# A change to a kernel

A Trainium2 kernel in Tile for eight cores. Each change is traced through the code before it is run; then its result is given, and at the end why.

## The inputs

From the reference program:

~~~python
kernel_name = 'mk_recurrent_d1_jaxref_r8_79795c'
~~~

The reference program's inputs, by name, type and shape, before any split over the cores:

~~~text
L0_attn_X: bfloat16 [8, 512, 128]
L0_attn_W_KQV: bfloat16 [384, 128]
L0_attn_W_O: bfloat16 [128, 128]
L0_ffn_norm_scale: bfloat16 [128]
L0_ffn_gate_w: bfloat16 [128, 8]
L0_ffn_gate_b: bfloat16 [8]
L0_ffn_mlp1_w: bfloat16 [8, 128, 512]
L0_ffn_mlp1_b: bfloat16 [8, 512]
L0_ffn_mlp2_w: bfloat16 [8, 256, 128]
L0_ffn_mlp2_b: bfloat16 [8, 128]
~~~

## The kernel

This version passes the check below.

~~~python
from contextlib import ExitStack
import numpy as np
import ml_dtypes
import concourse.bass as bass
from concourse import libnrt, mybir
BF = mybir.dt.bfloat16
F32 = mybir.dt.float32
ACT = mybir.ActivationFunctionType
ALU = mybir.AluOpType
ENG = mybir.EngineType
NH, DH, S, D, E = 16, 8, 512, 128, 8
ALPHA, LIMIT, EPS = 1.702, 7.0, 1e-5
SILU_CAP = ALPHA * LIMIT / (1.0 + float(np.exp(-ALPHA * LIMIT)))
def input_shard_spec():
    return {"L0_attn_X": (("core_a", "core_b", "hbm"), None, None)}
def _tables():
    bf = ml_dtypes.bfloat16
    p = np.arange(128)
    inv = 1.0 / 10000.0 ** (2.0 * ((p % DH) // 2) / DH)
    ang = inv[:, None] * np.arange(S)[None, :]
    sgn = np.where(p % 2 == 0, -1.0, 1.0)[:, None]
    rot = np.concatenate([np.cos(ang), sgn * np.sin(ang)], axis=1).astype(bf)
    qpos = (2 * np.arange(64)[None, :] + np.arange(2)[:, None]).reshape(1, 128)
    causal = np.where(qpos < p[:, None], -1e30, 0.0)
    idm = np.concatenate([np.eye(128), np.eye(128)[p ^ 1], causal], axis=1).astype(bf)
    iota = np.tile(np.arange(8, dtype=np.float32), (128, 1))
    hm = ((p[:, None] // DH) % 4 == np.arange(4)[None, :]).astype(np.float32)
    return rot, idm, np.concatenate([iota, hm], axis=1).astype(np.float32)
def bview(t, offset, dims):
    a = t[:] if not isinstance(t, bass.AP) else t
    return bass.AP(a.tensor, a.offset + offset, [list(a.ap[0])] + [list(d) for d in dims])
def kernel(tc, ins, outs):
    nc = tc.nc
    X = ins["L0_attn_X"]
    out = outs[0]
    rot_np, idm_np, io_np = _tables()
    rot_d = nc.inline_tensor(rot_np, name="tab_rot")
    idm_d = nc.inline_tensor(idm_np, name="tab_idm")
    io_d = nc.inline_tensor(io_np, name="tab_io")
    wt_d = nc.dram_tensor("wt_scratch", [8, S], BF)
    with (
        tc.sbuf_pool(name="sb", bufs=1) as sb,
        tc.sbuf_pool(name="wk", bufs=3) as wk,
        tc.psum_pool(name="ps", bufs=2) as ps,
        ExitStack() as late,
        tc.manual_schedule(engines={ENG.PE, ENG.Activation, ENG.DVE, ENG.Pool}),
    ):
        x = sb.tile([128, 4, D], BF, name="x")
        nc.sync.dma_start(out=x[:].rearrange("p (h j) d -> p h (j d)", h=2),
                          in_=X[0].rearrange("(h p j) d -> p h (j d)", h=2, j=2))
        idt = sb.tile([128, 384], BF, name="idt")
        nc.scalar.dma_start(out=idt[:], in_=idm_d[:, :])
        ident = idt[:, 0:128]
        nsc = sb.tile([128, 1], BF, name="nsc")
        nc.gpsimd.dma_start(out=nsc[:], in_=ins["L0_ffn_norm_scale"][:].unsqueeze(1))
        gw = sb.tile([128, E], BF, name="gw")
        nc.gpsimd.dma_start(out=gw[:], in_=ins["L0_ffn_gate_w"][:, :])
        b1 = sb.tile([128, E, 4], BF, name="b1")
        nc.gpsimd.dma_start(out=b1[:], in_=ins["L0_ffn_mlp1_b"][:, :].rearrange("e (p k) -> p e k", k=4))
        gb = sb.tile([128, E], BF, name="gb")
        nc.gpsimd.dma_start(out=gb[:], in_=ins["L0_ffn_gate_b"][:].partition_broadcast(128))
        io = sb.tile([128, 12], F32, name="io")
        nc.gpsimd.dma_start(out=io[:], in_=io_d[:, :])
        b2r = sb.tile([8, D], BF, name="b2r")
        nc.gpsimd.dma_start(out=b2r[:], in_=ins["L0_ffn_mlp2_b"][:, :])
        w1 = sb.tile([128, E, 512], BF, name="w1")
        def load_w1(e0, e1):
            nc.sync.dma_start(out=w1[:, e0:e1, :], in_=ins["L0_ffn_mlp1_w"][e0:e1].rearrange("e d f -> d e f"))
        wkqv = sb.tile([128, 3, D], BF, name="wkqv")
        nc.sync.dma_start(out=wkqv[:], in_=ins["L0_attn_W_KQV"][:, :].rearrange("(c e) d -> e c d", e=128))
        load_w1(0, 2)
        wo = sb.tile([128, D], BF, name="wo")
        nc.sync.dma_start(out=wo[:], in_=ins["L0_attn_W_O"][:, :])
        rot = sb.tile([128, 2 * S], BF, name="rot")
        nc.sync.dma_start(out=rot[:], in_=rot_d[:, :])
        C, Sn = rot[:, 0:S], rot[:, S:2 * S]
        load_w1(2, 5)
        load_w1(5, 8)
        w2 = sb.tile([128, E, 2, D], BF, name="w2")
        nc.sync.dma_start(out=w2[:], in_=ins["L0_ffn_mlp2_w"][:, :, :].rearrange("e (p c) d -> p e c d", c=2))
        warm = sb.tile([128, 1], F32, name="warm")
        nc.vector.memset(warm[:], 1.0)
        nc.scalar.activation(warm[:], warm[:], ACT.Sqrt)
        dummy = sb.tile([128, S], BF, name="dummy")
        nc.vector.memset(dummy[:], 0.0)
        every = sb.tile([128, 2, 8, 2 * D], BF, name="every")
        nc.vector.memset(every[:], 0.0)
        wpad = sb.tile([128, 4, 128], BF, name="wpad")
        nc.gpsimd.memset(wpad[:], 0.0)
        NPZ = 8
        pzs = [sb.tile([128, 4, 256], BF, name=f"pz{i}") for i in range(NPZ)]
        b2p = sb.tile([128, D], BF, name="b2p")
        st = sb.tile([128, 4, 6], F32, name="st")
        mv = sb.tile([128, 4, 2], F32, name="mv")
        for t in range(4):
            nc.vector.bn_stats(st[:, t, :], x[:, t, :])
        for t in range(4):
            nc.vector.bn_aggr(mv[:, t, :], st[:, t, :])
        mean, var = mv[:, :, 0], mv[:, :, 1]
        ve = sb.tile([128, 2, 4], F32, name="ve")
        s8 = sb.tile([128, 2, 4], F32, name="s8")
        r8 = sb.tile([128, 2, 4], F32, name="r8")
        nm1 = sb.tile([128, 4], F32, name="nm1")
        nc.vector.tensor_scalar(ve[:, 0, :], var, EPS, None, ALU.add)
        nc.vector.tensor_scalar(ve[:, 1, :], var, 1.0 + EPS, EPS * EPS, ALU.mult, ALU.add)
        nc.scalar.activation(s8[:], ve[:], ACT.Sqrt)
        nc.scalar.activation(warm[:], warm[:], ACT.Silu)
        ns32 = sb.tile([128, 1], F32, name="ns32")
        nc.scalar.copy(ns32[:], nsc[:])
        nc.vector.reciprocal(r8[:], s8[:])
        r1 = r8[:, 0, :]
        nc.vector.scalar_tensor_tensor(nm1[:], mean, -1.0, r1, ALU.mult, ALU.mult)
        xn = sb.tile([128, 4, D], BF, name="xn")
        zt = sb.tile([128, 4, D], BF, name="zt")
        for t in range(4):
            nc.vector.tensor_scalar(zt[:, t, :], x[:, t, :], mv[:, t, 0:1], r8[:, 1, t:t + 1], ALU.subtract, ALU.mult)
        for t in range(4):
            nc.scalar.activation(xn[:, t, :], x[:, t, :], ACT.Identity, scale=r1[:, t:t + 1], bias=nm1[:, t:t + 1])
        b1g = sb.tile([128, E, 2], F32, name="b1g")
        b1l = sb.tile([128, E, 2], F32, name="b1l")
        b1v = b1[:].rearrange("p e (c two) -> p e c two", two=2)
        nc.scalar.mul(b1g[:], b1v[:, :, :, 0], ALPHA)
        tT = sb.tile([128, S], BF, name="tT")
        xnT = sb.tile([128, S], BF, name="xnT")
        wT = sb.tile([128, 6, 128], BF, name="wT")
        wTp = sb.tile([128, S], BF, name="wTp")
        wB = sb.tile([128, E, S], BF, name="wB")
        sl = sb.tile([128, E, 2, S], BF, name="sl")
        kr = sb.tile([128, S], BF, name="kr")
        qr = sb.tile([128, S], BF, name="qr")
        vx = sb.tile([128, 4, NH, DH + 1], BF, name="vx")
        qm = sb.tile([128, 4, S], BF, name="qm")
        kmh = sb.tile([128, 4, S], BF, name="kmh")
        def w1s(e, c, lin):
            return bview(w1, e * 512 + 2 * c + lin, [[4, 128]])
        gts = {}
        def glu_mm(e):
            g = gts[e] = ps.tile([128, 2, S], F32, tag="s", name="g")
            for c in range(2):
                nc.tensor.matmul(g[:, c, :], lhsT=w1s(e, c, 0), rhs=tT[:], start=True, stop=True)
        def silu(e):
            for c in range(2):
                nc.scalar.activation(sl[:, e, c, :], gts[e][:, c, :], ACT.Silu, scale=ALPHA, bias=b1g[:, e, c:c + 1])
        def silu_gate(e):
            glu_mm(e)
            silu(e)
        with tc.psum_pool(name="pm", bufs=4) as pm:
            def mtile(shape, dt=F32):
                return pm.tile(shape, dt, tag="m", name="m")
            pt = mtile([128, S])
            for _ in range(10):
                nc.tensor.matmul(pt[:], lhsT=dummy[:, 0:128], rhs=dummy[:], start=True, stop=True)
            pa = mtile([128, 4, 128])
            for c in range(2):
                nc.tensor.matmul(pa[:, 2 * c:2 * c + 2, :], lhsT=wkqv[:, c, :], rhs=idt[:, 0:256], start=True, stop=True)
            pb_ = mtile([128, 2, 128], BF)
            nc.tensor.transpose(pb_[:, 0, :], wkqv[:, 2, :], ident)
            nc.tensor.transpose(pb_[:, 1, :], wo[:], ident)
            nc.gpsimd.tensor_scalar(b1l[:], b1v[:, :, :, 1], 1.0, None, ALU.add)
            nc.gpsimd.memset(vx[:], 1.0)
            nc.gpsimd.memset(qm[:], 0.0)
            nc.gpsimd.memset(b2p[:], 0.0)
            nc.gpsimd.tensor_scalar(b2p[0:8, :], b2r[:], ALPHA, None, ALU.mult)
            for pz in pzs:
                nc.gpsimd.memset(pz[:, :, 0:64], 0.0)
            pt = mtile([128, S], BF)
            for t in range(4):
                nc.tensor.transpose(pt[:, t * 128:(t + 1) * 128], zt[:, t, :], ident)
            nc.vector.tensor_scalar(tT[:], pt[:], ns32[:], None, ALU.mult)
            nc.vector.tensor_copy(wT[:, 0:4, :], pa[:])
            nc.vector.tensor_copy(wT[:, 4:6, :], pb_[:])
            lg_p = mtile([128, 4, E])
            for t in range(4):
                nc.tensor.matmul(lg_p[:, t, :], lhsT=tT[:, t * 128:(t + 1) * 128], rhs=gw[:], start=True, stop=True)
            glu_mm(0)
            glu_mm(1)
            silu(0)
            lg = sb.tile([128, 4, E], F32, name="lg")
            nc.vector.tensor_tensor(lg[:], lg_p[:], gb[:].unsqueeze(1).to_broadcast([128, 4, E]), ALU.add)
            mx = sb.tile([128, 4, 8], F32, name="mx")
            mi = sb.tile([128, 4, 8], mybir.dt.uint32, name="mi")
            mif = sb.tile([128, 4, 8], F32, name="mif")
            for t in range(4):
                nc.vector.max(mx[:, t, :], lg[:, t, :])
            for t in range(4):
                nc.vector.max_index(mi[:, t, :], mx[:, t, :], lg[:, t, :])
            dv = sb.tile([128, 4], F32, name="dv")
            pk = sb.tile([128, 2, 4], F32, name="pk")
            nc.vector.tensor_tensor(dv[:], mx[:, :, 0], mx[:, :, 1], ALU.subtract)
            nc.vector.tensor_copy(mif[:], mi[:])
            th = sb.tile([128, 4], F32, name="th")
            nc.scalar.activation(th[:], dv[:], ACT.Tanh, scale=0.5)
            silu(1)
            pt = mtile([128, S])
            for t in range(4):
                nc.tensor.matmul(bview(pt, (t // 2) * 256 + t % 2, [[2, 128]]), lhsT=xn[:, t, :], rhs=ident,
                                 start=True, stop=True, skip_group_check=True)
            nc.vector.tensor_copy(xnT[:], pt[:])
            iob = io[:, 0:8].unsqueeze(1).to_broadcast([128, 4, 8])
            eqs = [sb.tile([128, 4, 8], F32, name=f"eq{k}") for k in range(2)]
            for k in range(2):
                nc.vector.tensor_tensor(eqs[k][:], iob, mif[:, :, k:k + 1].to_broadcast([128, 4, 8]), ALU.is_equal)
            for k in range(2):
                nc.vector.tensor_scalar(pk[:, k, :], th[:], (0.5 - k) / ALPHA, 0.5 / ALPHA, ALU.mult, ALU.add)
            for k in range(2):
                nc.vector.tensor_tensor(eqs[k][:], eqs[k][:], pk[:, k, :].unsqueeze(2).to_broadcast([128, 4, 8]), ALU.mult)
            nc.vector.tensor_tensor(wpad[:, :, 0:8], eqs[0][:], eqs[1][:], ALU.add)
            def rot_mm(ci):
                p1 = mtile([128, S])
                nc.tensor.matmul(p1[:], lhsT=wT[:, 2 * ci, :], rhs=xnT[:], start=True, stop=True)
                p2 = mtile([128, S])
                nc.tensor.matmul(p2[:], lhsT=wT[:, 2 * ci + 1, :], rhs=xnT[:], start=True, stop=True)
                return p1, p2
            def rot_mul(ps12):
                t1 = wk.tile([128, S], BF, name="rp1")
                nc.vector.tensor_tensor(t1[:], ps12[0][:], C, ALU.mult)
                t2 = wk.tile([128, S], BF, name="rp2")
                nc.vector.tensor_tensor(t2[:], ps12[1][:], Sn, ALU.mult)
                return t1, t2
            def kmask(eng, j):
                eng.tensor_scalar(kmh[:, j, :], kr[:], io[:, 8 + j:9 + j], None, ALU.mult)
            kps = rot_mm(0)
            glu_mm(2)
            silu(2)
            qps = rot_mm(1)
            kt = rot_mul(kps)
            nc.gpsimd.tensor_tensor(kr[:], kt[0][:], kt[1][:], ALU.add)
            pt = mtile([128, S], BF)
            for t in range(4):
                nc.tensor.transpose(pt[:, t * 128:(t + 1) * 128], wpad[:, t, :], ident)
            nc.vector.tensor_copy(wTp[:], pt[:])
            nc.sync.dma_start(out=wt_d[:, :], in_=wTp[0:8, :])
            nc.sync.dma_start(out=wB[:, 0:2, :], in_=wt_d[0:2, :].partition_broadcast(128))
            nc.sync.dma_start(out=wB[:, 2:8, :], in_=wt_d[2:8, :].partition_broadcast(128))
            silu_gate(3)
            qt = rot_mul(qps)
            nc.gpsimd.tensor_tensor(qr[:], qt[0][:], qt[1][:], ALU.add)
            kmask(nc.vector, 0)
            for g in range(4):
                nc.gpsimd.tensor_copy(qm[32 * g:32 * g + 32, g, :], qr[32 * g:32 * g + 32, :])
            kmask(nc.gpsimd, 1)
            pv = mtile([128, 4, D])
            for t in range(4):
                nc.tensor.matmul(pv[:, t, :], lhsT=xnT[:, t * 128:(t + 1) * 128], rhs=wT[:, 4, :], start=True, stop=True)
            silu_gate(4)
            silu_gate(5)
            nc.scalar.copy(vx[:, :, :, 0:DH], pv[:].rearrange("p t (h d) -> p t h d", d=DH))
        pl = late.enter_context(tc.psum_pool(name="pl", bufs=2, reuse_waits="tile"))
        py = late.enter_context(tc.psum_pool(name="py", bufs=1, reuse_waits="tile"))
        y_p = py.tile([128, 4, D], F32, tag="y", name="y_p")
        mine = sb.tile([128, 4, D], BF, name="mine")
        att = sb.tile([128, 4, D], BF, name="att")
        gate = sb.tile([128, 4, D], F32, name="gate")
        z = sb.tile([128, 4, D], F32, name="z")
        tz = sb.tile([128, 4, D], F32, name="tz")
        rsc = float(DH) ** -0.5
        lcs, scs, acts, pbs, sps, ops = {}, {}, {}, {}, {}, {}
        def ltile(shape, dt=F32):
            return pl.tile(shape, dt, tag="l", name="l")
        def lin(e):
            lc = wk.tile([128, 2, S], BF, name="lc")
            for c in range(2):
                l = ltile([128, S])
                nc.tensor.matmul(l[:], lhsT=w1s(e, c, 1), rhs=tT[:], start=True, stop=True)
                nc.vector.tensor_tensor(lc[:, c, :], l[:], b1l[:, e, c:c + 1].to_broadcast([128, S]), ALU.add)
            lcs[e] = lc
        def glu(e):
            lc = lcs[e]
            sc = wk.tile([128, 2, S], BF, name="sc")
            nc.vector.tensor_scalar(sc[:], sl[:, e], SILU_CAP, None, ALU.min)
            nc.vector.tensor_scalar(lc[:], lc[:], LIMIT + 1.0, 1.0 - LIMIT, ALU.min, ALU.max)
            nc.vector.tensor_tensor(sc[:], sc[:], wB[:, e, :].unsqueeze(1).to_broadcast([128, 2, S]), ALU.mult)
            scs[e] = sc
        def product(e, eng):
            act = wk.tile([128, 2, S], BF, name="act")
            eng.tensor_tensor(act[:], lcs[e][:], scs[e][:], ALU.mult)
            acts[e] = act
        def second(e):
            act = acts[e]
            for t in (2, 3, 0, 1):
                for c in range(2):
                    nc.tensor.matmul(y_p[:, t, :], lhsT=act[:, c, t * 128:(t + 1) * 128], rhs=w2[:, e, c, :],
                                     start=(e == 0 and t == 2 and c == 0), stop=(e == E - 1 and c == 1),
                                     skip_group_check=True)
        def second_bias():
            for t in range(4):
                nc.tensor.matmul(y_p[:, t, :], lhsT=wTp[:, t * 128:(t + 1) * 128], rhs=b2p[:], start=False, stop=False,
                                 skip_group_check=True)
        def ffn_gate(half):
            r = slice(2 * half, 2 * half + 2)
            nc.vector.tensor_tensor(z[:, r, :], y_p[:, r, :], xn[:, r, :], ALU.add)
            nc.scalar.activation(tz[:, r, :], z[:, r, :], ACT.Tanh, scale=0.5)
        def ffn_gate2(half):
            r = slice(2 * half, 2 * half + 2)
            nc.vector.scalar_tensor_tensor(gate[:, r, :], tz[:, r, :], 1.0, z[:, r, :], ALU.add, ALU.mult)
        def heads(u):
            j, g = u // 2, 2 * (u % 2)
            return (4 * g + j, 4 * g + 4 + j)
        def scores(u, half, diag, mask_on_pe):
            sp = ps.tile([128, 2, S], F32, tag="s", name="sp")
            def mm(hh, h, kb, p0, n, off, jst, start):
                nc.tensor.matmul(bview(sp, hh * S + off, [[jst, 2], [1, n]]),
                                 lhsT=kmh[:, h % 4, kb * 128:(kb + 1) * 128],
                                 rhs=bview(qm, (h // 4) * S + 256 * half + 2 * p0, [[1, 2], [2, n]]),
                                 start=start, stop=True, skip_group_check=True)
            for hh, h in enumerate(heads(u)):
                if diag:
                    mm(hh, h, 2 * half, 0, 128, 128, 256, True)
                    mm(hh, h, 2 * half + 1, 64, 64, 64, 256, False)
                    if mask_on_pe:
                        nc.tensor.matmul(bview(sp, hh * S + 64, [[64, 2], [256, 2], [1, 64]]), lhsT=ident,
                                         rhs=bview(idt, 256, [[0, 2], [64, 2], [1, 64]]),
                                         start=False, stop=True, skip_group_check=True)
                else:
                    mm(hh, h, 0, 0, 128, 0, 128, True)
                    mm(hh, h, 1, 0, 128, 256, 128, False)
            if diag:
                pb = pzs[npz[0] % NPZ]
                npz[0] += 1
                nc.scalar.activation(pb[:, :, 64:256], bview(sp, 64, [[256, 4], [1, 192]]), ACT.Exp, scale=rsc)
            else:
                pb = wk.tile([128, 2, S], BF, name="pb", bufs=4)
                nc.scalar.activation(pb[:], sp[:], ACT.Exp, scale=rsc)
            pbs[u, half, diag] = pb
        npz = [0]
        def pool_mask(u, half):
            v = bview(pbs[u, half, True], 64, [[512, 2], [256, 2], [64, 2], [1, 64]])
            nc.gpsimd.affine_select(out=v, in_=v, pattern=[[0, 2], [1, 2], [0, 2], [2, 64]], base=0,
                                    channel_multiplier=-1, compare_op=ALU.is_ge, fill=0.0)
        def values(u, half, diag):
            first = half not in ops
            if first:
                ops[half] = py.tile([128, 2, NH, DH + 1], F32, tag="o", name="o_p")
            o_p, pb = ops[half], pbs[u, half, diag]
            for hh, h in enumerate(heads(u)):
                st = first and hh == 0
                for j in range(2):
                    if diag:
                        blocks = [(2 * half, 256 * j + 128), (2 * half + 1, 256 * j)]
                    else:
                        blocks = [(0, 128 * j), (1, 256 + 128 * j)]
                    for i, (kb, off) in enumerate(blocks):
                        nc.tensor.matmul(o_p[:, j, h, :], lhsT=bview(pb, hh * S + off, [[1, 128]]),
                                         rhs=vx[:, kb, h, :], start=st, stop=False,
                                         skip_group_check=True)
                        st = False
        sums = {}
        def out_norm(half):
            o_p = ops[half]
            rc = wk.tile([128, 2, NH], F32, name="rc")
            nc.vector.reciprocal(rc[:], o_p[:, :, :, DH])
            a = att[:, 2 * half:2 * half + 2, :].rearrange("p t (h d) -> p t h d", d=DH)
            for t in range(2):
                nc.vector.tensor_tensor(a[:, t], o_p[:, t, :, 0:DH],
                                        rc[:, t, :].unsqueeze(2).to_broadcast([128, NH, DH]), ALU.mult)
        def out_proj(half):
            at_p = ltile([128, 2, 128], BF)
            for t in range(2):
                nc.tensor.transpose(at_p[:, t, :], att[:, 2 * half + t, :], ident)
            aT = wk.tile([128, 2, 128], BF, name="aT")
            nc.vector.tensor_copy(aT[:], at_p[:])
            s_p = ltile([128, 2, D])
            for t in range(2):
                nc.tensor.matmul(s_p[:, t, :], lhsT=aT[:, t, :], rhs=wT[:, 5, :], start=True, stop=True)
            sums[half] = s_p
        def out_gate(half):
            r = slice(2 * half, 2 * half + 2)
            sg = wk.tile([128, 2, D], F32, name="sg")
            nc.vector.tensor_tensor(sg[:], sums[half][:], gate[:, r, :], ALU.mult)
            nc.vector.scalar_tensor_tensor(mine[:, r, :], sg[:], 0.5, x[:, r, :], ALU.mult, ALU.add)
        ev = []
        def at(t, fn, *a):
            ev.append((t, len(ev), fn, a))
        T0 = 12.7
        for e in range(6, E):
            at(12.2 + 1.15 * (e - 5), silu_gate, e)
        at(16.6, kmask, nc.gpsimd, 2)
        at(19.5, kmask, nc.gpsimd, 3)
        d = T0
        for e in range(E):
            on_dve = e in (0, 6, 7)
            at(d - 0.3, lin, e)
            at(d + 1.2, glu, e)
            d += 2.37
            at(d, product, e, nc.vector if on_dve else nc.gpsimd)
            at(d + (1.8 if on_dve else 4.4), second, e)
            d += 0.6 if on_dve else 0
        at(24, second_bias)
        units = []
        for u in range(8):
            units += [(u, 1, True, 0.70), (u, 1, False, 0.905)]
        units += [(u, 0, True, 0.70) for u in range(8)]
        t = 18.0
        for i, (u, half, diag, dur) in enumerate(units):
            on_pool = diag and (u < 6 if half else u < 4)
            at(t - 0.9, scores, u, half, diag, not on_pool)
            if on_pool:
                at(t + dur, pool_mask, u, half)
            at(t + dur + (3.2 if on_pool else 0.4), values, u, half, diag)
            t += dur
            if i == 15:
                at(t + 0.6, out_norm, 1)
                at(t + 2.5, out_proj, 1)
        t_moe = d + 2.4
        at(t + 0.6, out_norm, 0)
        at(t_moe - 0.01, ffn_gate, 1)
        at(t_moe, ffn_gate, 0)
        at(t + 0.61, out_proj, 0)
        at(t_moe + 0.9, ffn_gate2, 1)
        at(t_moe + 1.0, ffn_gate2, 0)
        at(t_moe + 1.1, out_gate, 1)
        at(t + 1.4, out_gate, 0)
        for _, _, fn, a in sorted(ev, key=lambda r: r[:2]):
            fn(*a)
        outv = out[:, :, :].rearrange("b (h p j) d -> p h b (j d)", h=2, j=2)
        with tc.collective(replica_groups=[list(range(8))], shared_outs=[every[:]], sems=2) as cc:
            for half in (1, 0):
                sem = cc.sems[half]
                part = mine[:, 2 * half:2 * half + 2, :].rearrange("p j d -> p (j d)")
                for arm in tc.SwitchCoreId([ENG.Pool], n=128):
                    rank = arm.logical % 8
                    phys = [libnrt.logical_to_physical_core_id(arm.logical - rank + r, 0) for r in range(8)]
                    masks = [libnrt.get_dma_mask_from_physical(p, phys[0]) for p in phys]
                    if rank:
                        cc.remote_dma(every[:, half, rank, :], part, remote_sem=sem,
                                      pid=phys[0] % 8, routing_id=arm.pa.rid, dma_engine_mask=masks[rank])
                    else:
                        cc.wait_entry_barrier(synchronizes=[])
                        cc.wait_inc(sem, sum(bin(m).count("1") for m in masks[1:]), acquire=[every[:, half, 1:8, :]])
                nc.sync.dma_start(out=outv[:, half, 0, :], in_=part)
                nc.sync.dma_start(out=outv[:, half, 1:8, :], in_=every[:, half, 1:8, :])
~~~

## The check

Each version is built for the chip and then run in the instruction-level simulator with its race detector on. The run must end, and the outputs must be finite and agree with the reference within bounds. A version can fail by a data race, a semaphore race, a deadlock, NaN or inf, wrong values, a read of memory that it has not written, or a refusal by the build. The simulator fills memory that was never written with NaN and refuses most reads of bytes that still belong to an earlier tile. Tile gives a tile its slot at its first write; tiles of one tag take their slots in the order in which the code first writes them, while other ready work may be reordered; a deadlock over slots is found when the kernel is built. The race detector takes semaphore waits and drains, with what follows from them, as order. Queue order serves between TensorE's matmuls and transposes, except in the row-tile case below; on another engine it does not order a compute instruction's write after an earlier compute instruction's read, whatever the distance. It also counts as data races, when nothing orders them, two engines on one PSUM bank and 32-partition quadrant, reads included; two matmuls from different row tiles of one tiling mode into one bank and quadrant; and two Pool instructions in which different Q7 cores both read or both write the same 16 partitions, the cores being counted from each operand's start partition. A wait on an engine's compute instruction covers its earlier compute instructions. Most reads of SBUF or PSUM bytes last written under another tensor's name are refused, padding included.

## Change 1, to the kernel above

~~~diff
--- before.py
+++ after.py
@@ -60,7 +60,7 @@
         gb = sb.tile([128, E], BF, name="gb")
         nc.gpsimd.dma_start(out=gb[:], in_=ins["L0_ffn_gate_b"][:].partition_broadcast(128))
         io = sb.tile([128, 12], F32, name="io")
-        nc.gpsimd.dma_start(out=io[:], in_=io_d[:, :])
+        nc.scalar.dma_start(out=io[:], in_=io_d[:, :])
         b2r = sb.tile([8, D], BF, name="b2r")
         nc.gpsimd.dma_start(out=b2r[:], in_=ins["L0_ffn_mlp2_b"][:, :])
         w1 = sb.tile([128, E, 512], BF, name="w1")
@@ -144,6 +144,13 @@
         def silu_gate(e):
             glu_mm(e)
             silu(e)
+        lcs = {}
+        def lin(e, tile_of):
+            lc = lcs[e] = wk.tile([128, 2, S], BF, name="lc")
+            for c in range(2):
+                l = tile_of([128, S])
+                nc.tensor.matmul(l[:], lhsT=w1s(e, c, 1), rhs=tT[:], start=True, stop=True)
+                nc.vector.tensor_tensor(lc[:, c, :], l[:], b1l[:, e, c:c + 1].to_broadcast([128, S]), ALU.add)
         with tc.psum_pool(name="pm", bufs=4) as pm:
             def mtile(shape, dt=F32):
                 return pm.tile(shape, dt, tag="m", name="m")
@@ -211,20 +218,17 @@
                 p2 = mtile([128, S])
                 nc.tensor.matmul(p2[:], lhsT=wT[:, 2 * ci + 1, :], rhs=xnT[:], start=True, stop=True)
                 return p1, p2
-            def rot_mul(ps12):
-                t1 = wk.tile([128, S], BF, name="rp1")
-                nc.vector.tensor_tensor(t1[:], ps12[0][:], C, ALU.mult)
-                t2 = wk.tile([128, S], BF, name="rp2")
-                nc.vector.tensor_tensor(t2[:], ps12[1][:], Sn, ALU.mult)
-                return t1, t2
+            def rot_mul(ps12, i):
+                t = wk.tile([128, S], BF, name=f"rp{i}")
+                nc.vector.tensor_tensor(t[:], ps12[i][:], (C, Sn)[i], ALU.mult)
+                return t
             def kmask(eng, j):
                 eng.tensor_scalar(kmh[:, j, :], kr[:], io[:, 8 + j:9 + j], None, ALU.mult)
             kps = rot_mm(0)
-            glu_mm(2)
-            silu(2)
+            silu_gate(2)
             qps = rot_mm(1)
-            kt = rot_mul(kps)
-            nc.gpsimd.tensor_tensor(kr[:], kt[0][:], kt[1][:], ALU.add)
+            silu_gate(3)
+            t1 = rot_mul(kps, 0)
             pt = mtile([128, S], BF)
             for t in range(4):
                 nc.tensor.transpose(pt[:, t * 128:(t + 1) * 128], wpad[:, t, :], ident)
@@ -232,9 +236,11 @@
             nc.sync.dma_start(out=wt_d[:, :], in_=wTp[0:8, :])
             nc.sync.dma_start(out=wB[:, 0:2, :], in_=wt_d[0:2, :].partition_broadcast(128))
             nc.sync.dma_start(out=wB[:, 2:8, :], in_=wt_d[2:8, :].partition_broadcast(128))
-            silu_gate(3)
-            qt = rot_mul(qps)
-            nc.gpsimd.tensor_tensor(qr[:], qt[0][:], qt[1][:], ALU.add)
+            t2 = rot_mul(kps, 1)
+            nc.gpsimd.tensor_tensor(kr[:], t1[:], t2[:], ALU.add)
+            t1 = rot_mul(qps, 0)
+            t2 = rot_mul(qps, 1)
+            nc.gpsimd.tensor_tensor(qr[:], t1[:], t2[:], ALU.add)
             kmask(nc.vector, 0)
             for g in range(4):
                 nc.gpsimd.tensor_copy(qm[32 * g:32 * g + 32, g, :], qr[32 * g:32 * g + 32, :])
@@ -242,7 +248,9 @@
             pv = mtile([128, 4, D])
             for t in range(4):
                 nc.tensor.matmul(pv[:, t, :], lhsT=xnT[:, t * 128:(t + 1) * 128], rhs=wT[:, 4, :], start=True, stop=True)
+            lin(0, mtile)
             silu_gate(4)
+            lin(1, mtile)
             silu_gate(5)
             nc.scalar.copy(vx[:, :, :, 0:DH], pv[:].rearrange("p t (h d) -> p t h d", d=DH))
         pl = late.enter_context(tc.psum_pool(name="pl", bufs=2, reuse_waits="tile"))
@@ -254,16 +262,9 @@
         z = sb.tile([128, 4, D], F32, name="z")
         tz = sb.tile([128, 4, D], F32, name="tz")
         rsc = float(DH) ** -0.5
-        lcs, scs, acts, pbs, sps, ops = {}, {}, {}, {}, {}, {}
+        scs, acts, pbs, ops = {}, {}, {}, {}
         def ltile(shape, dt=F32):
             return pl.tile(shape, dt, tag="l", name="l")
-        def lin(e):
-            lc = wk.tile([128, 2, S], BF, name="lc")
-            for c in range(2):
-                l = ltile([128, S])
-                nc.tensor.matmul(l[:], lhsT=w1s(e, c, 1), rhs=tT[:], start=True, stop=True)
-                nc.vector.tensor_tensor(lc[:, c, :], l[:], b1l[:, e, c:c + 1].to_broadcast([128, S]), ALU.add)
-            lcs[e] = lc
         def glu(e):
             lc = lcs[e]
             sc = wk.tile([128, 2, S], BF, name="sc")
@@ -371,44 +372,44 @@
         ev = []
         def at(t, fn, *a):
             ev.append((t, len(ev), fn, a))
-        T0 = 12.7
         for e in range(6, E):
             at(12.2 + 1.15 * (e - 5), silu_gate, e)
-        at(16.6, kmask, nc.gpsimd, 2)
-        at(19.5, kmask, nc.gpsimd, 3)
-        d = T0
+        at(17.0, kmask, nc.gpsimd, 2)
+        at(20.0, kmask, nc.gpsimd, 3)
+        d = 15.2
         for e in range(E):
             on_dve = e in (0, 6, 7)
-            at(d - 0.3, lin, e)
-            at(d + 1.2, glu, e)
-            d += 2.37
-            at(d, product, e, nc.vector if on_dve else nc.gpsimd)
-            at(d + (1.8 if on_dve else 4.4), second, e)
-            d += 0.6 if on_dve else 0
+            at(d, glu, e)
+            at(d + 1.3, product, e, nc.vector if on_dve else nc.gpsimd)
+            at(d + (3.4 if on_dve else 6.0), second, e)
+            d += 1.9 if on_dve else 1.3
+            if e + 2 < E:
+                at(d - 0.5, lin, e + 2, ltile)
+                d += 1.25
         at(24, second_bias)
         units = []
         for u in range(8):
-            units += [(u, 1, True, 0.70), (u, 1, False, 0.905)]
-        units += [(u, 0, True, 0.70) for u in range(8)]
-        t = 18.0
+            units += [(u, 1, True, 0.72), (u, 1, False, 0.93)]
+        units += [(u, 0, True, 0.72) for u in range(8)]
+        t = 19.6
         for i, (u, half, diag, dur) in enumerate(units):
-            on_pool = diag and (u < 6 if half else u < 4)
+            on_pool = diag and u < 6
             at(t - 0.9, scores, u, half, diag, not on_pool)
             if on_pool:
                 at(t + dur, pool_mask, u, half)
-            at(t + dur + (3.2 if on_pool else 0.4), values, u, half, diag)
+            at(t + dur + (3.0 if on_pool else 0.4), values, u, half, diag)
             t += dur
             if i == 15:
                 at(t + 0.6, out_norm, 1)
                 at(t + 2.5, out_proj, 1)
-        t_moe = d + 2.4
-        at(t + 0.6, out_norm, 0)
-        at(t_moe - 0.01, ffn_gate, 1)
-        at(t_moe, ffn_gate, 0)
-        at(t + 0.61, out_proj, 0)
+        t_moe = d + 2.2
+        at(t_moe, ffn_gate, 1)
+        at(t_moe + 0.01, ffn_gate, 0)
         at(t_moe + 0.9, ffn_gate2, 1)
         at(t_moe + 1.0, ffn_gate2, 0)
         at(t_moe + 1.1, out_gate, 1)
+        at(t + 0.6, out_norm, 0)
+        at(t + 0.61, out_proj, 0)
         at(t + 1.4, out_gate, 0)
         for _, _, fn, a in sorted(ev, key=lambda r: r[:2]):
             fn(*a)
~~~

### Trace

1. The diff, hunk by hunk.
 - `io` is loaded from the `nc.scalar` queue instead of the `nc.gpsimd` queue.
 - `lcs` and `lin(e, tile_of)` move ahead of the `pm` pool. `lin` draws its PSUM tile from the caller: tag "m" (4 bufs) or tag "l" (2 bufs).
 - `rot_mul` handles one half per call. Its tiles are now `rp0`, `rp1` (3 bufs each).
 - `silu_gate(2)` replaces its two calls. `silu_gate(3)` moves up, and the four rotation multiplies are split around the `wTp` transpose.
 - `lin(0, mtile)` and `lin(1, mtile)` go between `pv` and `silu_gate(4)`/`(5)`.
 - The old `lin`, `sps` and `T0` go.
 - The event times change, and `on_pool` becomes `u < 6` for both halves. The delay of pool-masked values goes from 3.2 to 3.0, and the tail is reordered.

2. `io` load. The readers are `iob` and `kmask`, later instructions on DVE and Pool. The Trainium skill allows ACT to issue a plain DMA by HWDGE. There is no cast: `io_d` and `io` are both float32. Tile supplies the wait on the load. Closed.

3. Names. `lin` uses `w1s`, `tT` and `b1l`. `b1l` is written by `nc.gpsimd.tensor_scalar(b1l[:], ...)` inside the `pm` block, before `lin(0, mtile)`. `lcs` exists before its first use, and the later line `scs, acts, pbs, ops = {}, {}, {}, {}` does not rebind it. `T0` and `sps` have no printed use left. The `t` inside `rot_mul` is local. Closed.

4. Tag "m", in first-write order: 1 warm-up `pt`, 2 `pa`, 3 `pb_`, 4 `zt` transposes, 5 `lg_p`, 6 `xn` transposes, 7-8 `kps`, 9-10 `qps`, 11 `wpad` transposes, 12 `pv`, 13-14 `lin(0)`, 15-16 `lin(1)`. Does tile 11 find a slot while 7-10 are held? `t1 = rot_mul(kps, 0)` stands before it and is the only reader of tile 7, so one slot is free. Tile 12 follows `rot_mul(kps, 1)` and both `qps` multiplies, so it finds room.

5. Does tile 16 need the slot of `pv`? The reader of `pv` is `nc.scalar.copy(vx...)`, placed after `silu_gate(5)`. Under a strict rotation tile 16 would wait for that copy. On ACT the copy stands behind `silu(5)`, which needs `glu_mm(5)`, which is behind tile 16's matmul on PE: a cycle. However, Tile takes slots from a free pool, and tiles 13 and 14 end with the DVE adds of `lin(0)`, traced earlier. With `pv` and tile 15 held, two slots can come free. No cycle by that rule; a small residual doubt remains about the slot choice.

6. Expert events. `d` starts at 15.2.
 - e=0: `glu` 15.2, `product` 16.5 on DVE, `second` 18.6, `lin(2)` 16.6.
 - e=1: `glu` 18.35, `product` 19.65, `second` 24.35, `lin(3)` 19.15.
 - e=2: `glu` 20.9, `product` 22.2, `second` 26.9, `lin(4)` 21.7.
 - e=3: `glu` 23.45, `product` 24.75, `second` 29.45, `lin(5)` 24.25.
 - e=4: `glu` 26.0, `product` 27.3, `second` 32.0, `lin(6)` 26.8.
 - e=5: `glu` 28.55, `product` 29.85, `second` 34.55, `lin(7)` 29.35.
 - e=6: `glu` 31.1, `product` 32.4, `second` 34.5.
 - e=7: `glu` 33.0, `product` 34.3, `second` 36.4. `d` ends at 34.9.
 
 The `lc` tag has 3 slots: `lin(3)` at 19.15 follows `product(0)` at 16.5, `lin(4)` at 21.7 follows `product(1)` at 19.65, and `lin(7)` at 29.35 follows `product(4)` at 27.3. The `act` tag: `product(4)` at 27.3 follows `second(1)` at 24.35, and `product(7)` at 34.3 follows `second(4)` at 32.0. Both close.

7. `y_p` accumulation. `second(0)` at 18.6 carries the only `start=True`, and `second_bias` at 24 follows it. `second(6)` precedes `second(5)`, but neither starts a group. `second(7)` at 36.4 precedes `ffn_gate` at `t_moe` = 37.1. Closed.

8. Attention, half 1. `t` starts at 19.6 and each pair takes 1.65. For u=5 the diagonal unit starts at 27.85, with values at 27.85 + 0.72 + 3.0 = 31.57. The last off-diagonal values, u=7, come at 32.8 + 0.4 = 33.2. `out_norm(1)` is at 33.4, after all of them. The first write of `ops[0]` comes later than 33.4, so the single "o" slot can pass on. Closed. `kmask` 2 and 3, at 17.0 and 20.0, precede the scores of u=4 (25.3) and u=6.

9. Attention, half 0. `t` starts at 32.8, with steps of 0.72, and ends at 38.56. With `on_pool = diag and u < 6`, values come at `t + 0.72 + 3.0`:
 - u=0: 36.52
 - u=3: 34.96 + 3.72 = 38.68
 - u=4: 35.68 + 3.72 = 39.40
 - u=5: 36.40 + 3.72 = 40.12
 - u=6: 37.12 + 0.72 + 0.4 = 38.24
 - u=7: 38.96

 Does `at(t + 0.6, out_norm, 0)` come after all of these? It stands at 38.56 + 0.6 = 39.16, before u=4 and u=5. In the earlier version `u < 4` put u=4 and u=5 on the short path; its last pool-masked unit, u=3, had values at 32.94 + 3.9 = 36.84, before `out_norm(0)` at 37.04. The change keeps the long delay for two more units without moving the normalisation.

10. Does the trace order follow those numbers? `sorted(ev, key=lambda r: r[:2])` then `fn(*a)` emits in time order, so `out_norm(0)` is traced before `values(4, 0, True)` and `values(5, 0, True)`. Tile derives dependencies from this order; a later write becomes a write-after-read, not a producer.

11. What does `out_norm(0)` read? `nc.vector.reciprocal(rc[:], o_p[:, :, :, DH])` covers 16 heads. `heads(4)` is (2, 6) and `heads(5)` is (10, 14). Each head's 9 columns are written only by its own `values` matmuls. The `start=True` on the first head clears written-bits over the bank, not data, by the Trainium skill, so it supplies no values. Those four heads are unwritten in this tile.

12. The physical bytes: tag "o" has `bufs=1`, so `ops[0]` sits where `ops[1]` was. Columns of heads 2, 6, 10 and 14 still belong to the half-1 tile. The read is of another tile's data, refused by the simulator. It needs no particular timing.

13. Remaining places. `pl`: `out_proj(1)` at 35.3 holds `s_p` until `out_gate(1)` at 38.2, before `out_proj(0)` at 39.17. `pzs`: reuse for u=0, half 0 at 31.9 follows values at 23.32. Both close.

14. Weighing. The slot cycle of step 5 would be met at the build, but needs strict rotation, which free-pool allocation contradicts. The early `out_norm(0)` is certain from the printed event times. The forecast is a refused read of `o_p` for heads 2, 6, 10 and 14.

Verdict before the run: it reads memory that it has not written, or goes out of bounds (chance of passing: 3 in 100).

### Result

The version read memory that it had not written, or went out of bounds.

~~~text
concourse.bass_interp.WorkerFailure: Worker process crashed during simulation: 1 (exit code 1), 2 (exit code 1), 3 (exit code 1), 4 (exit code 1), 5 (exit code 1), 6 (exit code 1), 7 (exit code 1), 8 (exit code 1)
Worker 1 raised RuntimeError: Attempt to read data for psum tensor o_p_847 (id: 64) accessed memory that's potentially conflicting with
- o_p_450 (line 334, id: 34)
(The other workers' errors are in this exception's `raised`, and on stderr.)
~~~

## Trying a fix

Steps 9 to 12 found this fault: `o_p_847` is the half-0 tile and `o_p_450` the half-1 tile in the same slot. `out_norm(0)`, at 39.16, must follow `values(5, 0, True)`, at 40.12, and its two successors must move with it.

~~~diff
--- before.py
+++ after.py
@@ -409,7 +409,7 @@
         at(t_moe + 1.0, ffn_gate2, 0)
         at(t_moe + 1.1, out_gate, 1)
-        at(t + 0.6, out_norm, 0)
-        at(t + 0.61, out_proj, 0)
-        at(t + 1.4, out_gate, 0)
+        at(t + 1.7, out_norm, 0)
+        at(t + 1.71, out_proj, 0)
+        at(t + 2.5, out_gate, 0)
         for _, _, fn, a in sorted(ev, key=lambda r: r[:2]):
             fn(*a)
~~~

With `t` at 38.56, `out_norm(0)` moves to 40.26, after `values(5, 0, True)` at 40.12, so all 16 heads are written first. `out_proj(0)` at 40.27 and `out_gate(0)` at 41.06 keep their order. No tile or slot is added, and `out_gate(1)` at 38.2 still precedes `out_proj(0)`. The remaining risk is a race or a wrong value that the crash hid; the recounted `lc`, `act` and `pzs` reuses make it small. Chance of passing: 88 in 100.

The patched version passed the check.

The run passes, so the order at 40.26 after 40.12 holds and no further fault stopped it; the patched version was not run on a chip. The patch cures the fault: the reciprocal now follows the values of all 16 heads. It keeps `on_pool` for units 4 and 5, and gives up the earlier trace place of the three tail events. The bound `u < 6` for half 0 is another place to mend.

## Why change 1 failed

Trace order decides what a read sees: Tile makes a later write wait for an earlier read, but never makes it that read's producer. With `bufs=1` the unwritten columns are still the older tile's, which the check refuses. Before the change `u < 4` kept the last pool-masked values at 36.84, before `out_norm(0)` at 37.04. A chip would be harmed as well: four heads of half 0 would take what half 1 left in PSUM.

The trace in hindsight. The forecast was right. Steps 9 to 12 decided it.

The doubt of step 5 about the slot of `pv` is settled for the build: this version was built and reached simulation, and the patched version keeps the same `lin(1, mtile)` placement and passes. That step rested partly on a guess about slot choice.

Recounted: the expert times of step 6, 33.2 and 33.4 in step 8, 36.84 and 37.04 for the earlier kernel in step 9, and the reuse of `pzs` in step 13 at 31.9 after 23.32. These hold.

To carry over. When a change moves a producer or a reader in a time-sorted event list, for example by putting units onto a path with a longer delay, recompute the latest producer's time for each unit against the time of the event that reads the whole tile, since trace order decides what that read sees.
